# A change to a kernel

A Trainium2 kernel in raw Bass. Each change is traced through the code before it is run; then its result is given, and at the end why.

## The inputs

From the reference program:

~~~python
kernel_name = 'mk_prb_d1_jaxref_r4_a8c214'
_drawn_inputs = setup_inputs
def setup_inputs(seed: int=0):
    np.random.seed(seed)
    _w = jnp.asarray
    def _L0_attn_setup():
        import jax, jax.numpy as jnp
        import numpy as np
        LAMBDA_0 = 1.0
        EPS = 1e-06
        key = jax.random.key(seed)
        ks = jax.random.split(key, 5)
        B, T, D, H = (4, 512, 256, 128)
        x = jax.random.normal(ks[0], (B, T, D), dtype=jnp.float32)
        Wq = jax.random.normal(ks[1], (H, D), dtype=jnp.float32) * D ** (-0.5)
        Wk = jax.random.normal(ks[2], (H, D), dtype=jnp.float32) * D ** (-0.5)
        Wv = jax.random.normal(ks[3], (H, D), dtype=jnp.float32) * D ** (-0.5)
        Wo = jax.random.normal(ks[4], (D, H), dtype=jnp.float32) * H ** (-0.5)
        bq = jnp.zeros((H,), jnp.float32)
        bk = jnp.zeros((H,), jnp.float32)
        bv = jnp.zeros((H,), jnp.float32)
        bo = jnp.zeros((D,), jnp.float32)
        return {'x': x, 'Wq': Wq, 'bq': bq, 'Wk': Wk, 'bk': bk, 'Wv': Wv, 'bv': bv, 'Wo': Wo, 'bo': bo}
    _L0_attn_in = _L0_attn_setup()
    def _L0_ffn_setup():
        import jax, jax.numpy as jnp
        import numpy as np
        IN_DIM = 256
        OUT_DIM = 256
        NUM_EXPERTS = 8
        TOP_K = 2
        key = jax.random.key(seed)
        ks = jax.random.split(key, 5)
        s = 1.0 / np.sqrt(IN_DIM)
        x = jax.random.normal(ks[0], (4, 512, IN_DIM), dtype=jnp.float32)
        Wg = jax.random.uniform(ks[1], (IN_DIM, NUM_EXPERTS), jnp.float32, -s, s)
        bg = jnp.zeros((NUM_EXPERTS,), jnp.float32)
        We = jax.random.uniform(ks[2], (NUM_EXPERTS, OUT_DIM, IN_DIM), jnp.float32, -s, s)
        be = jax.random.uniform(ks[3], (NUM_EXPERTS, OUT_DIM), jnp.float32, -s, s)
        return {'x': x, 'Wg': Wg, 'bg': bg, 'We': We, 'be': be}
    _L0_ffn_in = _L0_ffn_setup()
    _d = {'L0_attn_x': _L0_attn_in['x'], 'L0_attn_Wq': _L0_attn_in['Wq'], 'L0_attn_bq': _L0_attn_in['bq'], 'L0_attn_Wk': _L0_attn_in['Wk'], 'L0_attn_bk': _L0_attn_in['bk'], 'L0_attn_Wv': _L0_attn_in['Wv'], 'L0_attn_bv': _L0_attn_in['bv'], 'L0_attn_Wo': _L0_attn_in['Wo'], 'L0_attn_bo': _L0_attn_in['bo'], 'L0_ffn_Wg': _L0_ffn_in['Wg'], 'L0_ffn_bg': _L0_ffn_in['bg'], 'L0_ffn_We': _L0_ffn_in['We'], 'L0_ffn_be': _L0_ffn_in['be']}
    _x0 = _d['L0_attn_x']
    _d['L0_attn_x'] = jax.random.normal(jax.random.fold_in(jax.random.key(seed), 1), (4, 2048, 256), dtype=_x0.dtype)
    del _x0
    return _d
def setup_inputs(seed=0):
    import zlib
    import numpy as np
    out = dict(_drawn_inputs(seed))
    spreads = {'L0_attn_bq': (0.0, 0.1),
     'L0_attn_bk': (0.0, 0.1),
     'L0_attn_bv': (0.0, 0.1),
     'L0_attn_bo': (0.0, 2.0),
     'L0_ffn_bg': (0.0, 2.0)}
    factors = {'L0_ffn_Wg': 8.0, 'L0_ffn_We': 8.0, 'L0_ffn_be': 191.986}
    for name, (base, spread) in spreads.items():
        noise = np.random.default_rng([zlib.crc32(name.encode()), seed]).standard_normal(out[name].shape)
        drawn = base * np.exp(spread * noise) if base else spread * noise
        out[name] = jnp.asarray(drawn.astype(out[name].dtype))
    for name, factor in factors.items():
        out[name] = (out[name] * factor).astype(out[name].dtype)
    return out
~~~

## The kernel

This version passes the check below. Parts that the changes do not touch are left out, as marked.

~~~python
from contextlib import ExitStack
import concourse.bass as bass
from concourse import mybir
F32 = mybir.dt.float32
F32R = mybir.dt.float32r
I32 = mybir.dt.int32
BF16 = mybir.dt.bfloat16
F16 = mybir.dt.float16
ALU = mybir.AluOpType
ACT = mybir.ActivationFunctionType
AX = mybir.AxisListType.X
P = 128
LN_EPS = 1e-5
NORM_EPS = 1e-6
BLK = 32
# ... lines 16 to 44 left out
        for engine, time in takers(job):
# ... lines 46 to 49 left out
class Tally:
    def __init__(self):
        self.n, self.at = 0, {}
    def add(self, key):
        self.n += 1
        self.at[key] = self.n
class Steps:
    def __init__(self, eng, sem):
        self.eng, self.sem, self.base, self.n = eng, sem, 0, 0
    def done(self, ins):
        ins.then_inc(self.sem, 1)
        self.n += 1
    def wait(self, but=0):
        self.eng.wait_ge(self.sem, self.base + (self.n - but))
    def loop(self, i, per):
        self.start = self.base + self.n
        self.base, self.n = self.start + i * per, 0
    def end(self, rounds, per):
        assert self.n == per, (self.n, per)
        self.base, self.n = self.start + rounds * per, 0
def build(nc, x, wqkvg, bias_row, we, be_bo, wo, out):
    B, T, D = x.shape
    H = wo.shape[0]
    E = be_bo.shape[0] - 1
    DC = D // P
    K = T // P
    NP = B * K
    N = B * T
    NQ = 3 * H + E
    HALF = P // 2
    NJ = HALF // BLK
    RANKS = 2
    QK = 4
    NQR = K // QK
    QT_TILES = QK * B
    CAP = N + P
# ... lines 86 to 96 stand in the diff
    ys_v = [t[0:N, :].rearrange("(b k p) d -> k p b d", p=P, b=B) for t in ys]
    rows = [nc.dram_tensor(f"rows{r}", [E * CAP + SPARE * P, ROW], F32, kind="Internal").ap() for r in range(RANKS)]
    v_dram = nc.dram_tensor("v_dram", [K, P, B, H], F32, kind="Internal").ap()
    CLASSES = (1, 6, K - 1)
    grades = [newton_scales(1.0 + P * k) for k in CLASSES]
    start64, scales64 = newton_scales(1.0 + HALF)
    NIT64 = len(scales64) - 1
    GROWS = B * 3 * (E + 1)
    X16 = 64.0
    NS = 8
    HALVES = 2
    def chunk_of(s, n):
        return (s + 1, s + NS)[n] if s < NS - 1 else (0, K - 1)[n]
    def pair_of(s):
        return 2 * s, 2 * s + 1
    slot_of = {chunk_of(s, n): (s, n) for s in range(NS) for n in range(2)}
    def first_of(s):
        return 0 if chunk_of(s, 0) else 1
    def grade_of(k):
        return next(c for c, most in enumerate(CLASSES) if k <= most)
    def scales_of(s, n):
        if n == HALVES:
            return scales64
        return grades[grade_of(chunk_of(s, n))][1] if chunk_of(s, n) else [1.0]
    def nit_of(s, n):
        return len(scales_of(s, n)) - 1
    def low_of(s, n):
        return nit_of(s, n) - (1 if n == HALVES else 2)
    def plan_of(s):
        plan = []
        for n in range(3):
            for it in range(nit_of(s, n)):
                kind = "low" if it < low_of(s, n) - 1 else "both" if it == low_of(s, n) - 1 else "whole"
                plan += [(n, "T", it, kind), (n, "X", it, "last" if it == nit_of(s, n) - 1 else kind)]
            if n == HALVES:
                plan += [(n, "F", 0, "")] + [(n, "V", part, "") for part in range(4)]
# ... lines 133 to 165 left out
    for i, (s, n, step, it) in enumerate(turns):
# ... lines 167 to 175 left out
        elif last:
            dve_at.add((s, n, "D", 0))
# ... lines 178 to 193 left out
        else:
            dve_at.add((s, n, "H", it))
        for q in range(NS):
            if packed[q] == i:
                act_at.add((q, HALVES, "R", 0))
                dve_at.add((q, HALVES, "I", 0))
                pool_at.add((q, HALVES, "S", 0))
                pool_at.add((q, HALVES, "L", 0))
    assert B == 4 and D == 2 * H and H == P and K == 2 * NS
    assert NJ == RANKS and NQR == 4 and N // P + E == 2 * PAIRS and 2 * SPARE == QT_TILES
    with ExitStack() as ctx:
        def sem(name):
            return ctx.enter_context(nc.semaphore(name))
        def sb_in(stack):
            return lambda name, shape, dt=F32: stack.enter_context(nc.sbuf_tensor(name, shape, dt))
        def ps_in(stack):
            return lambda name, shape: stack.enter_context(nc.psum_tensor(name, shape, F32))
        sb = sb_in(ctx)
        GR = sb("GR", [P, NP, 2 * P])
        QT = sb("QT", [P, NP, P])
        sdot = sb("sdot", [P, NP])
        RDall = sb("RDall", [P, NP])
        ident = sb("ident", [P, P])
        gates = sb("gates", [P, NP, E + 1])
        with ExitStack() as s0:
            ring0 = sb_in(s0)("ring0", [P, QT_TILES, D + 4])
        wo_hi = sb("wo_hi", [P, D], F32R)
        wo_lo = sb("wo_lo", [P, D], F32R)
        bebo4 = sb("bebo4", [GROWS, B, D], F32R)
        g_parts = sb("g_parts", [P, NP, 3, E + 1])
        wo_land = sb("wo_land", [P, D])
        be_land = sb("be_land", [GROWS, D])
        be_lo = sb("be_lo", [GROWS, D])
        be_hi = sb("be_hi", [GROWS, D], F32R)
        mask_hi = sb("mask_hi", [P, B])
        mask_lo = sb("mask_lo", [P, B])
# ... lines 230 to 235 stand in the diff
            chosen_w = sb("chosen_w", [P, NP // 2, E])
            place = sb("place", [P, NQR, RANKS, QT_TILES], I32)
            tail_place = sb("tail_place", [P, RANKS, E], I32)
            total = sb("total", [P, RANKS, E])
            token = sb("token", [P, NP], I32)
            spare_id = sb("spare_id", [P, QT_TILES], I32)
            lane = sb("lane", [P, 1])
            upto = sb("upto", [P, E, E])
            tiles_a = sb("tiles_a", [P, RANKS, E])
            tiles_b = sb("tiles_b", [P, RANKS, E])
            cum = sb("cum", [P, RANKS, E])
            cum_in = sb("cum_in", [P, RANKS, E, E])
            past = sb("past", [P, RANKS, E])
            skip = sb("skip", [P, RANKS, E])
            found = sb("found", [P, 2 * RANKS])
            table = sb("table", [P, 2 * RANKS], I32)
            twoI = sb("twoI", [P, P])
            firstI = [sb(f"firstI{c}", [P, P]) for c in range(len(CLASSES))]
            firstI64 = sb("firstI64", [P, P])
            deltaI = sb("deltaI", [P, P])
            ident16 = sb("ident16", [P, P], F16)
            before_me = sb("before_me", [P, P], BF16)
            ones = sb("ones", [P, P], BF16)
            with ExitStack() as s1:
                sb = sb_in(s1)
                ps = ps_in(s1)
                ring = [ring0, sb("ring1", [P, QT_TILES, D + 4]), ring2]
                qx = [sb(f"qx{i}", [P, B, DC, P]) for i in range(2)]
                wq = sb("wq", [P, DC, NQ])
                bias_bc = sb("bias_bc", [P, NQ])
                mean = sb("mean", [P, NP])
                rstd = sb("rstd", [P, NP])
                shift = sb("shift", [P, NP])
                qkv0 = sb("qkv0", [P, B, NQ])
                ksq = sb("ksq", [P, B, H], BF16)
                kq = sb("kq", [P, B, H], BF16)
# ... lines 272 to 295 left out
                region = sb("region", [P, E])
                region_lane = sb("region_lane", [P, E])
                taken = sb("taken", [P, RANKS, E])
                taken_new = sb("taken_new", [P, RANKS, E])
                taken16 = sb("taken16", [P, RANKS, E], BF16)
                tx = [ps(f"tx{i}", [P, B, P]) for i in range(2)]
                tu = [ps(f"tu{i}", [P, B, P]) for i in range(2)]
                qb = [ps(f"qb{i}", [P, 512]) for i in range(2)]
                psS = ps("psS", [P, B, P])
                psC = ps("psC", [P, RANKS, QT_TILES, E])
            with ExitStack() as s2f:
                sb = sb_in(s2f)
                X = [sb(f"X{i}", [P, B, P]) for i in range(NS)]
                sb("gap_f", [P, 64 + 2 * NS * P])
                Vn = [sb(f"Vn{i}", [P, B, P]) for i in range(NS)]
            with ExitStack() as s2:
                sb = sb_in(s2)
                ps = ps_in(s2)
                Xr = [sb(f"Xr{i}", [P, 2, B, P], F16)[:, 0] for i in range(NS)]
                sb("gap", [P, 64])
                Sr = [sb(f"Sr{i}", [P, B, P], F16) for i in range(NS)]
                Vr = [sb(f"Vr{i}", [P, 2, B, P], F16)[:, 0] for i in range(NS)]
                Sl = [sb(f"Sl{i}", [P, B, P], F16) for i in range(NS)]
                Fst = [t[0:HALF].rearrange("r b (h c) -> r (b h) c", h=2).rearrange("r (h b) c -> r h b c", h=2)
                       for t in Vn]
                bank = [ps(f"bank{i}", [P, B, P]) for i in range(8)]
                pA = [bank[i] for i in (0, 1, 4, 5, 6, 2, 3, 7)]
                pA2 = [t[:].rearrange("p b n -> p (b n)") for t in pA]
            ring2_flat = ring2[:].rearrange("p a n -> p (a n)")
            Sst = [ring2_flat[:, s * B * P:(s + 1) * B * P].rearrange("p (b n) -> p b n", b=B) for s in range(NS)]
            with ExitStack() as s3b:
                sb = sb_in(s3b)
                work = sb("work", [P, BLK, BLK])
                prod = sb("prod", [P, BLK, BLK])
                below = sb("below", [P, BLK, BLK])
                RD = sb("RD", [P, BLK])
# ... lines 332 to 338 stand in the diff
                pP = ps("pP", [P, B, 2 * P])
                pU = ps("pU", [P, B, 2 * P])
                pYb = ps("pYb", [P, BLK // 2, P])
                pWork = pP[:].rearrange("p b n -> p (b n)").rearrange("p (c r) -> p c r", c=BLK)
                pXs = [pYb[:, 4 * i:4 * i + 4, :].rearrange("p (t c) m -> p t c m", c=DC) for i in range(2)]
                pYs = [pYb[:, 8 + 4 * i:12 + 4 * i, :].rearrange("p (t c) m -> p t (c m)", c=DC) for i in range(2)]
            with ExitStack() as s3c:
                pYa = ps_in(s3c)("pYa", [P, BLK // 2, P])
        with ExitStack() as s4:
            sb = sb_in(s4)
            ps = ps_in(s4)
            Wst = [sb(f"Wst{i}", [P, B, P]) for i in range(2)]
            WT = sb("WT", [P, B, P])
            gst = sb("gst", [P, P])
            gT = sb("gT", [P, P], F32R)
            Vs = sb("Vs", [P, B, H])
            SD = sb("SD", [P, NP])
            upper = sb("upper", [P, P])
            PTm = sb("PTm", [P, B, P])
# ... lines 358 to 366 stand in the diff
            pM = ps("pM", [P, B, H])
            pOut = ps("pOut", [P, B, D])
            pG = ps("pG", [P, 512])
            pW = ps("pW", [P, B, P])
        weights_loaded = sem("weights_loaded")
        we_loaded = sem("we_loaded")
        consts_ready = sem("consts_ready")
        pool_step = sem("pool_step")
        dve_step = sem("dve_step")
        x_loaded = [sem(f"x_loaded{i}") for i in range(5)]
        var_ready = sem("var_ready")
        std_ready = sem("std_ready")
        rstd_ready = sem("rstd_ready")
        xn_ready = sem("xn_ready")
        xT_full = sem("xT_full")
        xT_kept = sem("xT_kept")
        uq_full = sem("uq_full")
        uq_kept = sem("uq_kept")
        qb_full = [sem(f"qb_full{i}") for i in range(2)]
        qkv_ready = sem("qkv_ready")
        squares_done = sem("squares_done")
        norm_ready = sem("norm_ready")
        u_ready = sem("u_ready")
        v_stored = [sem(f"v_stored{i}") for i in range(2)]
        gram_done = sem("gram_done")
        prefix_kept = sem("prefix_kept")
        second_ready = sem("second_ready")
        exp_ready = sem("exp_ready")
        chosen_ready = sem("chosen_ready")
        weight_ready = sem("weight_ready")
        taken_ready = sem("taken_ready")
        count_full = sem("count_full")
        place_ready = sem("place_ready")
        tail_ready = sem("tail_ready")
        labelled = sem("labelled")
        rows_out = [sem(f"rows_out{i}") for i in range(2 * QK)]
# ... lines 403 to 411 left out
        xs_loaded = [sem(f"xs_loaded{i}") for i in range(SLOTS)]
        ys_sent = [sem(f"ys_sent{i}") for i in range(SLOTS)]
# ... lines 414 to 422 left out
        y_full = sem("y_full")
# ... lines 424 to 442 left out
        vs_ready = sem("vs_ready")
        pt_full = sem("pt_full")
        pt_masked = sem("pt_masked")
        ot_full = sem("ot_full")
        ot_high = sem("ot_high")
        ot_ready = sem("ot_ready")
        m_full = sem("m_full")
        m_zeroed = sem("m_zeroed")
        m_kept = sem("m_kept")
        out_full = sem("out_full")
        in_loaded = [sem(f"in_loaded{i}") for i in range(2)]
        v_loaded = sem("v_loaded")
        in_summed = sem("in_summed")
        out_kept = sem("out_kept")
        out_ready = sem("out_ready")
        out_stored = [sem(f"out_stored{i}") for i in range(2)]
        block = ctx.enter_context(nc.Block())
        def within(g, n):
            return not isinstance(g, int) or g < n
        def grp(k):
            return bass.ds(k * B, B)
        CONSTS1 = 14
        CONSTS = 17
        def quarter(q):
            return slice(q * QT_TILES, (q + 1) * QT_TILES)
        def ring_of(k):
            return ring[k // QK % 3][:, k % QK * B:(k % QK + 1) * B, 2:2 + D]
        def columns(r):
            return slice(2 * r, 2 * r + ROW)
        def x_of(r):
            return slice(2, 2 + D) if r == 0 else slice(0, D)
        def id_of(r):
            return slice(0, 1) if r == 0 else slice(D + 1, D + 2)
        def gate_of(r):
            return slice(1, 2) if r == 0 else slice(D, D + 1)
        SENT = 16 * RANKS * B
# ... lines 479 to 484 stand in the diff
        spare_base = N
        @block.sync
        def _(sp):
            def load_x(k):
                if k >= 12:
                    sp.wait_ge(rows_out[k - 12], SENT)
                sp.dma_start(ring_of(k), x_v[k]).then_inc(x_loaded[load_group(k)[0]], 16)
            def store_v(k):
                sp.wait_ge(qkv_ready, (k + 1) * B)
                sp.dma_start(v_dram[k], qkv[k % 2][:, :, 2 * H:3 * H]).then_inc(v_stored[k % 2], 16)
            load_x(0)
            sp.dma_start(wq[:], wqkvg.rearrange("(c p) n -> p c n", p=P)).then_inc(weights_loaded, 16)
            sp.dma_start(bias_bc[:], bias_row.partition_broadcast(P)).then_inc(weights_loaded, 16)
            for k in range(1, 12):
                load_x(k)
            sp.dma_start(we_sb[:], we.rearrange("(c p) n -> p c n", p=P)).then_inc(we_loaded, 16)
            for k in range(K):
                store_v(k)
                if k + 6 >= 12 and k + 6 < K:
                    load_x(k + 6)
            sp.wait_ge(spare_ready, 1)
            for r in range(RANKS):
                sp.dma_start(rows[r][E * CAP:E * CAP + SPARE * P, :].rearrange("(u p) n -> p u n", p=P),
                             spare[:, SPARE:2 * SPARE, columns(r)]).then_inc(spare_out, 16)
            for k in range(2 * QK):
                sp.wait_ge(rows_out[k], 2 * SENT)
            sp.dma_start(wo_land[:], wo).then_inc(out_weights_loaded, 16)
            for n in range(B * 3):
                sp.dma_start(be_land[(E + 1) * n:(E + 1) * (n + 1), :], be_bo).then_inc(out_weights_loaded, 16)
            sp.wait_ge(tail_out, 16 * RANKS * E)
            sp.wait_ge(spare_out, 16 * RANKS)
            sp.wait_ge(table_ready, 1)
            sp.wait_ge(by_dve, dve_at.n)
            sp.wait_ge(by_act, act_at.n)
            for n in range(RANKS * PAIRS):
                r, slot = n // PAIRS, n % SLOTS
                if n >= SLOTS:
                    sp.wait_ge(ys_sent[slot], n // SLOTS * 32)
                for t in range(2):
# ... lines 524 to 530 stand in the diff
                    sp.wait_ge(blocks_gathered, 2 * NJ)
                if 0 <= k < K:
                    sp.dma_start(GR[:, grp(k), 0:P], v_dram[k]).then_inc(v_loaded, 16)
            def load_x_again(k, par):
                sp.dma_start(xin[par][:], x_v[k]).then_inc(in_loaded[par], 16)
            def load_ys(k, par):
                for r in range(RANKS):
                    sp.dma_start(yin[r][par][:], ys_v[r][k]).then_inc(in_loaded[par], 16)
# ... lines 539 to 549 stand in the diff
                par = k % 2
                store_out(k, par)
                if k + 2 < K:
                    load_ys(k + 2, par)
                    load_x_again(k + 2, par)
            for par in range(2):
                sp.wait_ge(out_stored[par], 16 * (K // 2))
        @block.gpsimd
        def _(pool):
            gp = nc.gpsimd
            st = Steps(pool, pool_step)
            st.done(gp.memset(ident[:], 0.0))
            st.wait()
            gp.affine_select(out=ident[:], in_=ident[:], compare_op=ALU.not_equal, fill=1.0, base=0,
                            pattern=[[-1, P]], channel_multiplier=1).then_inc(consts_ready, 1)
            st.done(gp.iota(region_int[:], pattern=[[CAP, E]], base=0, channel_multiplier=0))
            st.done(gp.iota(lane_int[:], pattern=[[0, 1]], base=0, channel_multiplier=1))
            for e in range(E):
                gp.memset(rev[:, e:e + 1], float(E - e))
            gp.memset(taken[:], 0.0)
            gp.memset(taken16[:], 0.0).then_inc(consts_ready, 1)
            st.done(gp.memset(ones[:], 1.0))
            st.done(gp.memset(before_me[:], 1.0))
            st.done(gp.memset(upto[:], 1.0))
            st.wait()
            gp.affine_select(out=before_me[:], in_=before_me[:], compare_op=ALU.is_gt, fill=0.0, base=0,
                            pattern=[[1, P]], channel_multiplier=-1).then_inc(consts_ready, 1)
            gp.affine_select(out=upto[:], in_=upto[:], compare_op=ALU.is_ge, fill=0.0, base=0,
                            pattern=[[1, E], [-1, E]], channel_multiplier=0).then_inc(consts_ready, 1)
            st.done(gp.tensor_copy(region[:], region_int[:]))
            st.done(gp.tensor_copy(lane[:], lane_int[:]))
            st.wait()
            gp.tensor_tensor(region_lane[:], region[:], lane[:].broadcast_to([P, E]), ALU.add).then_inc(consts_ready, 1)
            pool.wait_ge(consts_ready, 5)
            gp.tensor_copy(GR[:, 0:B, 0:P], ident[:].unsqueeze(1).broadcast_to([P, B, P])).then_inc(consts_ready, 1)
            st.done(gp.iota(token[:].rearrange("p (k b) -> p k b", b=B), pattern=[[P, K], [T, B]], base=0,
# ... lines 586 to 597 left out
            def label(q):
# ... lines 599 to 602 left out
                gp.tensor_copy(rows_q[:, :, 0:D + 4:D + 3].bitcast(I32),
                              token[:, quarter(q)].unsqueeze(2).broadcast_to([P, QT_TILES, 2])).then_inc(labelled, 1)
                pool.wait_ge(weight_ready, q + 1)
                gp.tensor_copy(rows_q[:, :, 1:D + 3:D + 1], weight[:, quarter(q), :]).then_inc(labelled, 1)
# ... lines 607 to 647 left out
            def send_tails():
# ... lines 649 to 652 left out
                gp.tensor_copy(spare[:, :, 0:D + 4:D + 3].bitcast(I32),
# ... lines 654 to 711 left out
                    assert sent == 2 * QT_TILES
                    for k in range(2 * QK):
                        pool.wait_ge(rows_out[k], 2 * SENT)
                    pool.wait_ge(tail_out, 16 * RANKS * E)
                    pool.wait_ge(spare_out, 16 * RANKS)
                    gp.memset(ring2_flat[:, 0:NS * B * P], 0.0).then_inc(sst_clear, 1)
            pool.wait_ge(by_dve, dve_at.n)
            pool.wait_ge(by_act, act_at.n)
            for k in range(2 * QK):
                pool.wait_ge(rows_out[k], 2 * SENT)
            st.done(gp.memset(mask_hi[:], 1.0))
            st.done(gp.memset(mask_lo[:], 1.0))
            st.wait()
            for mask, lo, hi in ((mask_hi, 0, 2), (mask_lo, 2, 3)):
                step = 3 * (E + 1)
                st.done(gp.affine_select(out=mask[:], in_=mask[:], compare_op=ALU.is_ge, fill=0.0,
                                                base=-lo * (E + 1), pattern=[[-step, B]], channel_multiplier=1))
                st.wait()
                gp.affine_select(out=mask[:], in_=mask[:], compare_op=ALU.is_ge, fill=0.0,
                                        base=hi * (E + 1) - 1, pattern=[[step, B]], channel_multiplier=-1)\
                    .then_inc(consts_ready, 1)
            st.done(gp.memset(below[:], 1.0))
            st.wait()
            gp.affine_select(out=below[:], in_=below[:], compare_op=ALU.is_gt, fill=0.0, base=0,
                            pattern=[[1, BLK], [-1, BLK]], channel_multiplier=0).then_inc(consts3, 1)
            def send_back(n):
                r, slot = n // PAIRS, n % SLOTS
                for t in range(2):
                    pool.wait_ge(ys_ready, 2 * n + t + 1)
                    gp.indirect_dma_start(
                        ys[r], bass.IndirectOffsetOnAxis(ap=xs[slot][:, t, id_of(r)].bitcast(I32), axis=0),
                        xs[slot][:, t, x_of(r)], None).then_inc(ys_sent[slot], 16)
            for j in range(NJ):
                if j:
                    pool.wait_ge(panel_full, j * K)
                for par in range(2):
# ... lines 748 to 754 stand in the diff
            st.done(gp.memset(gst[:], 0.0))
            st.wait()
            gp.affine_select(out=upper[:], in_=upper[:], compare_op=ALU.is_ge, fill=0.0, base=0,
                                    pattern=[[1, P]], channel_multiplier=-1).then_inc(consts_ready, 1)
            def stage_gates(k):
                if not (isinstance(k, int) and k == 0):
                    pool.wait_ge(gt_full, k)
                gp.tensor_copy(gst[:, 0:GROWS].rearrange("p (b f) -> p b f", b=B),
                                      g_parts[:, grp(k)].rearrange("p b a e -> p b (a e)")).then_inc(gates_staged, 1)
            def add_in(k, par, i):
                pool.wait_ge(in_loaded[par], i * 48 + 48)
                gp.tensor_tensor(xin[par][:], xin[par][:], yin[0][par][:], ALU.add).then_inc(in_summed, 1)
            pool.wait_ge(gates_split, 1)
            stage_gates(0)
            pool.wait_ge(gates_staged, 1)
            for k in range(K - 2):
                par = k % 2
                stage_gates(k + 1)
                add_in(k, par, k // 2)
                pool.wait_ge(gates_staged, k + 2)
                pool.wait_ge(in_summed, k + 1)
            stage_gates(K - 1)
            for k in (K - 2, K - 1):
                add_in(k, k % 2, K // 2 - 1)
        @block.scalar
        def _(act):
            def copy(o, i, scale=1.0):
                return nc.scalar.activation(o, i, ACT.Copy, scale=scale)
            def sqrt_var(g):
                act.wait_ge(var_ready, g + 1)
                nc.scalar.activation(std[g % 2][:], veps[g % 2][:], ACT.Sqrt).then_inc(std_ready, 1)
            def normalise(g):
                act.wait_ge(rstd_ready, g + 1)
                xt = ring_of(g)
                for t in range(B):
                    n = g * B + t
# ... lines 791 to 851 left out
            for i, (s, n, step, it) in enumerate(turns):
                nit, low = nit_of(s, n), low_of(s, n)
                if step not in ("T", "V"):
                    act.wait_ge(product, product_at.at[s, n, step, it])
                if step == "T" and it == low - 1 and n == 0:
                    act.wait_ge(product, product_at.at[s, n, step, it])
                    copy(Sr[s][:], GR[:, grp(chunk_of(s, 1)), 0:P]).then_inc(by_act, 1)
                if step == "X" and it < nit - 1:
                    x = Xr if it < low - 1 else X
                    scale = scales_of(s, n)[it + 1] * (0.5 / X16 if it == low - 1 else 1.0)
                    copy(x[s][:], pA[s][:], scale).then_inc(by_act, 1)
                    if it == nit - 2:
                        act.wait_ge(by_act, act_at.at[s, n, "E", it])
                        copy(Sl[s][:], X[s][:], X16).then_inc(by_act, 1)
                elif step == "X" and n == HALVES:
                    act.wait_ge(by_dve, dve_at.at[s, n, "D", 0])
                    copy(X[s][0:HALF, :, HALF:P], X[s][HALF:P, :, HALF:P]).then_inc(by_act, 1)
                elif step == "AU":
                    copy(Vn[s][:], pA[s][:]).then_inc(by_act, 1)
                elif step == "G":
                    copy(GR[:, grp(chunk_of(s, n)), 0:P], pA[s][:]).then_inc(by_act, 1)
                elif step == "TR":
                    copy(GR[:, grp(chunk_of(s, n)), P:2 * P], pA[s][:]).then_inc(by_act, 1)
                elif step == "F":
                    copy(Vn[s][0:HALF].rearrange("p b n -> p (b n)"), pA2[s][0:HALF]).then_inc(by_act, 1)
                for q in range(NS):
                    if packed[q] == i:
                        act.wait_ge(by_pool, pool_at.at[q, HALVES, "C", 0])
                        pack_blocks(q, Sr[q])
                if i == CHOOSE_OTHER:
                    second_weight(NQR - 1)
            def keep_xs(n):
                act.wait_ge(xsT_full, n + 1)
                if n >= 2:
                    act.wait_ge(ys_full, n - 1)
                copy(xsT[n % 2][:], pXs[n % 2]).then_inc(xsT_kept, 1)
            def weigh(n):
                r, slot = n // PAIRS, n % SLOTS
                act.wait_ge(ys_full, n + 1)
# ... lines 891 to 899 stand in the diff
                    break
                act.wait_ge(yt_ready, 2 * j * K + 4)
                def keep_panel(g):
                    act.wait_ge(panel_full, g + (j * K + 1))
                    copy(GR[:, grp(g), BLK * (j + 1):2 * P], pP[:, :, BLK * (j + 1):2 * P]).then_inc(panel_kept, 1)
                def stage_yt(g, par):
                    for h in range(2):
                        copy(YT[par][y_rows(j, h), :, y_rows(j, h)], YTs[y_rows(j, h), grp(g), :]).then_inc(yt_ready, 1)
                with act.Fori(0, K // 2 - 1) as i:
                    for par in range(2):
                        keep_panel(i * 2 + par)
                        stage_yt(i * 2 + par + 2, par)
                keep_panel(K - 2)
                keep_panel(K - 1)
            act.wait_ge(yt_ready, 2 * (NJ - 1) * K + 4)
            def stage_yt4(k, par):
                for h in range(2):
                    rows64 = y_rows(NJ - 1, h)
                    copy(YT[par][rows64, :, rows64], YTs[rows64, grp(k), :]).then_inc(yt_ready, 1)
            def keep_w(k, par, done):
                act.wait_ge(w_full, k + 1)
                if done is not None:
                    act.wait_ge(m_full, done)
                copy(Wst[par][:], pW[:]).then_inc(w_staged, 1)
            def keep_wt(k):
                act.wait_ge(wt_full, k + 1)
                copy(WT[:], pWT[:]).then_inc(wt_ready, 1)
            def keep_ot(k):
                act.wait_ge(ot_full, k + 1)
                if not (isinstance(k, int) and k == 0):
                    act.wait_ge(out_full, k)
                copy(O_hi[:], pOT[:]).then_inc(ot_high, 1)
            def keep_m(k):
                act.wait_ge(m_full, k + 1)
                copy(MT[:], pM[:]).then_inc(m_kept, 1)
            def keep_gt(k):
# ... lines 936 to 964 left out
        def _(dve):
# ... lines 966 to 976 left out
            def join_stats(g):
# ... lines 978 to 984 left out
                st.done(v.scalar_tensor_tensor(veps[g % 2][:], msum[:, :, 1], 1.0 / D, mdiff[:], ALU.mult, ALU.add))
# ... lines 986 to 1130 left out
            def make_table():
# ... lines 1132 to 1149 left out
                v.tensor_scalar(table[:, RANKS:2 * RANKS], found[:, RANKS:2 * RANKS], float(D), None, ALU.mult)
# ... lines 1151 to 1236 left out
            for j in range(NJ):
                dve.wait_ge(blocks_gathered, 2 * j + 1)
                v.tensor_copy(work[:, 0:BLK // 2], pWork[:, 0:BLK // 2])
                dve.wait_ge(blocks_gathered, 2 * j + 2)
                v.tensor_copy(work[:, BLK // 2:BLK], pWork[:, BLK // 2:BLK]).then_inc(blocks_copied, 1)
                dve.wait_ge(blocks_copied, j + 1)
                for c in range(BLK):
                    r = BLK - 1 - c
# ... lines 1245 to 1250 left out
                    st.done(v.tensor_tensor(prod[:, 0:r], work[:, c:c + 1, :].broadcast_to([P, r, BLK]),
                                            work[:, c + 1:BLK, c:c + 1].broadcast_to([P, r, BLK]), ALU.mult))
                    st.wait()
                    st.done(v.scalar_tensor_tensor(work[:, c + 1:BLK], prod[:, 0:r], RD[:, c:c + 1],
                                                   work[:, c + 1:BLK], ALU.mult, ALU.subtract, reverse1=True))
# ... lines 1256 to 1258 left out
                v.memset(work[:].rearrange("p a b -> p (a b)")[:, 0:BLK * BLK:BLK + 1], 1.0)\
                    .then_inc(blocks_factored, 1)
                for part, (c0, c1) in enumerate(Y_PARTS):
                    dve.wait_ge(y_full, len(Y_PARTS) * j + part + 1)
                    rd = int(part == 0)
                    for h in range(2):
                        if rd:
                            v.tensor_copy(RDall[y_rows(j, h)], pYa[0:BLK, 0, h * HALF:(h + 1) * HALF])
                        ins = v.tensor_copy(YTs[y_rows(j, h), :, c0:c1].rearrange("c p i -> c i p"),
                                            pYa[0:BLK, rd:rd + c1 - c0, h * HALF:(h + 1) * HALF])
                    ins.then_inc(y_kept, 1)
                dve.wait_ge(y_kept, len(Y_PARTS) * (j + 1))
# ... lines 1271 to 1275 left out
                if j == 0:
# ... lines 1277 to 1279 left out
                    def make_lt(g, par):
# ... lines 1281 to 1283 left out
                        for h in range(2):
                            rows, cols = y_rows(j, h), y_rows(j + 1, h)
                            v.tensor_tensor(LT[par][rows, :, cols], GR[rows, grp(g), cols],
                                            RDall[rows, grp(g)].unsqueeze(2).broadcast_to([BLK, B, BLK]),
                                            ALU.mult).then_inc(lt_ready, 1)
                    def update(g):
                        dve.wait_ge(update_full, g + (j * K + 1))
                        v.tensor_tensor(GR[:, grp(g), BLK:2 * P], GR[:, grp(g), BLK:2 * P],
                                        pU[:, :, BLK:2 * P], ALU.subtract).then_inc(update_done, 1)
# ... lines 1293 to 1301 left out
            dve.wait_ge(ys_ready, 2 * RANKS * PAIRS)
# ... lines 1303 to 1318 left out
            def finish(k, par, i):
# ... lines 1320 to 1325 left out
                v.tensor_tensor(obuf[par][:], obuf[par][:], xin[par][:], ALU.add).then_inc(out_ready, 1)
# ... lines 1327 to 1348 left out
        def _(pe):
# ... lines 1350 to 1440 left out
            for i, (s, n, step, it) in enumerate(turns):
# ... lines 1442 to 1469 left out
                elif step == "AU":
                    pe.wait_ge(uq_kept, 2 * K)
                    if nit:
                        pe.wait_ge(by_dve, dve_at.at[s, n, "D", 0])
# ... lines 1474 to 1511 left out
            def xs_transpose(n):
                r, slot = n // PAIRS, n % SLOTS
                pe.wait_ge(xs_loaded[slot], 32 * (n // SLOTS + 1))
                if n >= 2:
                    pe.wait_ge(xsT_kept, n - 1)
                at = x_of(r).start
                for t in range(2):
                    for c in range(DC):
                        ins = tr(pXs[n % 2][:, t, c], xs[slot][:, t, at + c * P:at + (c + 1) * P], ident[:])
                ins.then_inc(xsT_full, 1)
            def experts(n):
                r = n // PAIRS
                pe.wait_ge(xsT_kept, n + 1)
                if n >= 2:
                    pe.wait_ge(ys_ready, 2 * (n - 1))
                for t in range(2):
                    j = 2 * (n % PAIRS) + t
                    at = pe.value_load(table[j:j + 1, RANKS + r:RANKS + r + 1], min_val=0, max_val=(E - 1) * D)
                    for c in range(DC):
                        ins = mm(pYs[n % 2][:, t], xsT[n % 2][:, t, c], we_sb[:, c, bass.ds(at, D)],
                                 start=(c == 0), stop=(c == DC - 1))
                ins.then_inc(ys_full, 1)
            def y_transpose(j, part):
                if part == 0:
                    pe.wait_ge(blocks_factored, j + 1)
                    tr(pYa[0:BLK, 0], RD[:], ident[:])
                elif part:
                    pe.wait_ge(y_kept, len(Y_PARTS) * j + part)
                c0, c1 = Y_PARTS[part]
                for c in range(c0, c1):
                    ins = tr(pYa[0:BLK, c - c0 + (part == 0)], work[:, c], ident[:])
                ins.then_inc(y_full, 1)
            pe.wait_ge(by_dve, dve_at.n)
            pe.wait_ge(by_act, act_at.n)
            for j in range(NJ):
                if j:
                    pe.wait_ge(update_done, j * K)
                    pe.wait_ge(panel_kept, j * K)
                for c in range(BLK):
                    for h in range(2):
                        at = HALF * h + BLK * j
                        ins = mm(pWork[HALF * h:HALF * (h + 1), c], GR[:, :, at + c], ident[:, at:at + BLK],
# ... lines 1554 to 1569 stand in the diff
                    break
                c0 = BLK * (j + 1)
                def panel(g, par, seen):
                    pe.wait_ge(yt_ready, g * 2 + (2 * j * K + 2))
                    if seen:
                        pe.wait_ge(panel_kept, g + j * K)
                    for b in range(B):
                        ins = mm(pP[:, b, c0:2 * P], YT[par][:, b], prob(g, b, slice(0, P), slice(c0, 2 * P)),
                                 start=True, stop=True)
                    ins.then_inc(panel_full, 1)
                def trail(g, par, seen):
                    pe.wait_ge(lt_ready, g * 2 + (2 * j * K + 2))
                    if seen:
                        pe.wait_ge(update_done, g + j * K)
                    for b in range(B):
                        ins = mm(pU[:, b, c0:2 * P], LT[par][:, b], prob(g, b, slice(0, P), slice(c0, 2 * P)),
                                 start=True, stop=True)
                    ins.then_inc(update_full, 1)
                panel(0, 0, False)
                panel(1, 1, True)
                trail(0, 0, False)
                panel(2, 0, True)
                trail(1, 1, True)
                with pe.Fori(1, K // 2 - 1) as i:
                    for par in range(2):
                        g = i * 2 + par
                        panel(g + 1, 1 - par, True)
                        trail(g, par, True)
                panel(K - 1, 1, True)
                trail(K - 2, 0, True)
                trail(K - 1, 1, True)
            def q_of(k, b):
                return QT[:, bass.ds(k * B + b, 1), :].squeeze(1)
            def w_transpose(k, par):
                pe.wait_ge(w_staged, k + 1)
                for b in range(B):
# ... lines 1606 to 1644 left out
            pe.wait_ge(ys_ready, 2 * RANKS * PAIRS)
            def last_panel(k, par, seen):
                pe.wait_ge(yt_ready, k * 2 + (2 * (NJ - 1) * K + 2))
# ... lines 1648 to 1676 left out
def kernel(**inputs):
# ... lines 1678 to 1681 left out
    E, O, D = a["L0_ffn_We"].shape
    arrays = {
# ... lines 1684 to 1686 left out
        "we": a["L0_ffn_We"].transpose(2, 0, 1).reshape(D, E * O),
# ... lines 1688 to 1701 left out
~~~

## The check

Each version is built for the chip and then run in the instruction-level simulator with its race detector on. The run must end, and the outputs must be finite and agree with the reference within bounds. A version can fail by a data race, a semaphore race, a deadlock, NaN or inf, wrong values, a read of memory that it has not written, or a refusal by the build. The simulator fills memory that was never written with NaN and refuses most reads of bytes that still belong to an earlier tile.

## Change 1, to the kernel above

~~~diff
--- before.py
+++ after.py
@@ -86,11 +86,13 @@
     SPARE = E
     PAIRS = (N // P + E) // 2
     ROW = D + 2
-    SLOTS = 8
+    SLOTS = 12
+    MAIN_SLOTS = 8
+    FIRST_PAIRS = 42
     BIG = 8388608.0
     Y_PARTS = ((0, 10), (10, 21), (21, 32))
-    Y_AFTER = 23
-    V_AFTER = SLOTS + 2
+    Y_AFTER = 26
+    V_AFTER = SLOTS
     x_v = x.rearrange("b (k p) d -> k p b d", p=P)
     out_v = out.rearrange("b (k p) d -> k p b d", p=P)
     ys = [nc.dram_tensor(f"ys{r}", [N + 2 * SPARE * P, D], F32, kind="Internal").ap() for r in range(RANKS)]
@@ -230,6 +232,8 @@
         with ExitStack() as sm:
             sb = sb_in(sm)
             we_sb = sb("we_sb", [P, DC, E * D])
+            with ExitStack() as sw:
+                xs_more = [sb_in(sw)(f"xs{i}", [P, 2, ROW]) for i in range(MAIN_SLOTS, SLOTS)]
             ring2 = sb("ring2", [P, QT_TILES, D + 4])
             chosen = sb("chosen", [P, RANKS, NP, E], BF16)
             weight = sb("weight", [P, NP, RANKS])
@@ -332,7 +336,7 @@
                 YTs = sb("YTs", [P, NP, BLK])
                 YT = [sb(f"YT{i}", [P, B, P]) for i in range(2)]
                 LT = [sb(f"LT{i}", [P, B, P]) for i in range(2)]
-                xs = [sb(f"xs{i}", [P, 2, ROW]) for i in range(SLOTS)]
+                xs = [sb(f"xs{i}", [P, 2, ROW]) for i in range(MAIN_SLOTS)] + xs_more
                 xsT = [sb(f"xsT{i}", [P, 2, DC, P]) for i in range(2)]
             with ExitStack() as s3:
                 ps = ps_in(s3)
@@ -358,9 +362,9 @@
             MT = sb("MT", [P, B, H])
             O_hi = sb("O_hi", [P, B, P], F32R)
             O_lo = sb("O_lo", [P, B, P], F32R)
-            xin = [sb(f"xin{i}", [P, B, D]) for i in range(2)]
             yin = [[sb(f"yin{r}_{i}", [P, B, D]) for i in range(2)] for r in range(RANKS)]
             obuf = [sb(f"obuf{i}", [P, B, D]) for i in range(2)]
+            xin = [sb(f"xin{i}", [P, B, D]) for i in range(2)]
             pWT = ps("pWT", [P, B, P])
             pPT = ps("pPT", [P, B, P])
             pOT = ps("pOT", [P, B, P])
@@ -479,6 +483,10 @@
         def load_group(k):
             return ((0, 1), (1, 1), (2, 2), (2, 2), (3, 4), (3, 4), (3, 4), (3, 4), (4, 4), (4, 4), (4, 4), (4, 4),
                     (0, 2), (1, 2), (2, 4), (2, 4))[k]
+        def pairs_of(j):
+            return range(FIRST_PAIRS) if j == 0 else range(FIRST_PAIRS, RANKS * PAIRS)
+        def uses(s):
+            return len(range(s, RANKS * PAIRS, SLOTS))
         def y_rows(j, h):
             return slice(HALF * h + BLK * j, HALF * h + BLK * (j + 1))
         spare = ring[2]
@@ -524,7 +532,7 @@
                     j = 2 * (n % PAIRS) + t
                     at = sp.value_load(table[j:j + 1, r:r + 1], min_val=0, max_val=E * CAP + (SPARE - 1) * P)
                     sp.dma_start(xs[slot][:, t], rows[r][bass.ds(at, P), :]).then_inc(xs_loaded[slot], 16)
-                k = n - PAIRS - V_AFTER
+                k = n - FIRST_PAIRS - V_AFTER
                 if k == 0:
                     sp.wait_ge(v_stored[0], 16 * K // 2)
                     sp.wait_ge(v_stored[1], 16 * K // 2)
@@ -539,11 +547,11 @@
             def store_out(k, par):
                 sp.wait_ge(out_ready, k + 1)
                 sp.dma_start(out_v[k], obuf[par][:]).then_inc(out_stored[par], 16)
+            sp.wait_ge(y_full, len(Y_PARTS) * NJ)
             for k in range(2):
                 load_x_again(k, k)
             for s in range(SLOTS):
-                sp.wait_ge(ys_sent[s], RANKS * PAIRS // SLOTS * 32)
-            sp.wait_ge(y_full, len(Y_PARTS) * NJ)
+                sp.wait_ge(ys_sent[s], uses(s) * 32)
             load_ys(0, 0)
             load_ys(1, 1)
             for k in range(K):
@@ -748,7 +756,7 @@
                     gp.tensor_copy(YT[par][:], ident[:].unsqueeze(1).broadcast_to([P, B, P])).then_inc(yt_blank, 1)
                     if j == 0:
                         gp.memset(LT[par][:], 0.0).then_inc(lt_blank, 1)
-                for n in range(j * PAIRS, (j + 1) * PAIRS):
+                for n in pairs_of(j):
                     send_back(n)
             pool.wait_ge(ys_full, RANKS * PAIRS)
             st.done(gp.memset(upper[:], 1.0))
@@ -891,9 +899,10 @@
                 for t in range(2):
                     copy(xs[slot][:, t, x_of(r)], pYs[n % 2][:, t], xs[slot][:, t, gate_of(r)]).then_inc(ys_ready, 1)
             for j in range(NJ):
-                keep_xs(j * PAIRS)
-                for n in range(j * PAIRS, (j + 1) * PAIRS):
-                    if n + 1 < (j + 1) * PAIRS:
+                pairs = pairs_of(j)
+                keep_xs(pairs[0])
+                for n in pairs:
+                    if n + 1 in pairs:
                         keep_xs(n + 1)
                     weigh(n)
                 if j == NJ - 1:
@@ -1554,16 +1563,19 @@
                                  start=True, stop=True)
                     if c % (BLK // 2) == BLK // 2 - 1:
                         ins.then_inc(blocks_gathered, 1)
+                    if c == BLK // 2 - 1:
+                        for n in pairs_of(j)[0:2]:
+                            xs_transpose(n)
                 pe.wait_ge(blocks_copied, j + 1)
                 if j == 0:
                     pe.wait_ge(we_loaded, 16)
                     pe.wait_ge(table_ready, 1)
-                xs_transpose(j * PAIRS)
-                for n in range(j * PAIRS, (j + 1) * PAIRS):
-                    if n + 1 < (j + 1) * PAIRS:
+                pairs = pairs_of(j)
+                for n in pairs:
+                    if n + 1 in pairs[2:]:
                         xs_transpose(n + 1)
                     experts(n)
-                    part = n - j * PAIRS - Y_AFTER
+                    part = n - pairs[0] - Y_AFTER
                     if 0 <= part < len(Y_PARTS):
                         y_transpose(j, part)
                 if j == NJ - 1:
~~~

### Trace

1. The hunks in order.
- Constants: SLOTS 8→12, MAIN_SLOTS 8, FIRST_PAIRS 42, Y_AFTER 26, V_AFTER 12.
- `xs_more`: four buffers in a closed stack `sw` between `we_sb` and `ring2`.
- `xs`: eight buffers in `s3b` plus `xs_more`.
- `xin` moves behind `yin` and `obuf` in `s4`.
- `pairs_of`, `uses` are new.
- Sync: V loads start at n = 54; the `y_full` wait now stands before `load_x_again`; final `ys_sent` waits use `uses(s)*32`.
- GpSimd, ScalarE and TensorE loops follow `pairs_of(j)`.
- TensorE: two `xs_transpose` calls move into the gather, after c = 15.

2. Counts. N = 8192 and E = 8, so PAIRS = 36 and there are 72 pairs. `pairs_of(0)` is 0..41, `pairs_of(1)` is 42..71. `uses(s)` is 6 for every s, so the final wait is 192, which is six pairs of two DMAs at 16. The reuse wait for n = 12 is 32, for n = 42 (slot 6) is 96, for n = 71 (slot 11) is 160. Each equals exactly the sends of the earlier pairs in that slot.

3. Can TensorE hang in the gather? At j = 0 it needs `xs_loaded` for pairs 0 and 1. Sync loads them after `table_ready`, `by_dve`, `by_act` and the row stores, none of which needs the second half of this gather. At j = 1, `xs_transpose(43)` needs `xsT_kept` ≥ 42, which ScalarE gives by `keep_xs(41)`. Loads 42 and 43 need the sends of 30 and 31, issued by GpSimd before `panel_full`. Sync stops on `blocks_gathered` ≥ 4 only at n = 54, behind loads 42 and 43. No cycle.

4. Order of the ping-pong. TensorE runs X0, X1, E0, X2, E1; `n + 1 in pairs[2:]` gives 2..41, then 44..71, each once. ScalarE runs keep 0, keep 1, weigh 0, keep 2. X2 waits `xsT_kept` ≥ 1, keep 2 waits `ys_full` ≥ 1, E2 waits `ys_ready` ≥ 2. Every reuse of `pXs`, `xsT` and `pYs` is covered.

5. Could the transposes collide with the gather's PSUM? `pP` is banks 0-1, `pU` 2-3, `pYb` 4-7. `pXs` is banks 4 and 5; DVE copies `pWork` from bank 0 meanwhile. Different banks. Earlier users of banks 4-5 are closed by TensorE's waits on `by_dve` and `by_act`.

6. Y transposes run at offsets 26..28: n = 26..28 and n = 68..70, inside both ranges. V loads cover k = 0..15 at n = 54..69. The `blocks_gathered` wait puts them behind the last gather's reads of columns 0:P, and TensorE entered that gather after `panel_kept` and `update_done`.

7. First use of `xs_more`. Bytes relative to the start of `sm`: `we_sb` is 2·2048·4 = 16384 B, so `xs8` starts at 16384. Each is 2·258·4 = 2064 B; the four end at 24688, inside `ring2` (16384..33024). `ring2` serves as ring, as `spare` and as `Sst`. Sync waits `rows_out`, `tail_out`, `spare_out`, `by_dve` and `by_act` before the first load. The last `Sst` consumers feed products that those tallies cover, as far as the printed lines show; the pack and its pool steps are left out.

8. Last use of `xs_more`, against `s4`, which starts at the same byte since `sm` is closed. `Wst` to 4096, `WT` 6144, `gst` 6656, `gT` 7168, `Vs` 9216, `SD` 9472, `upper` 9984, `PTm` 12032, `MT` 14080, `O_hi` 16128, `O_lo` 18176, `yin` 34560, `obuf` 42752, `xin` 50944.

9. Is the moved `xin` (42752..50944) safe? It falls on `work`, `prod` and the first bytes of `below`: the printed `sm` tensors end near 42592. The new position of `sp.wait_ge(y_full, len(Y_PARTS) * NJ)` puts the x loads behind TensorE's last read of `work`, which itself followed `blocks_factored`. `yin` overlaps `xs_more` from 18176 and is loaded only after all twelve `ys_sent` waits. Both close.

10. `O_lo` occupies 16128..18176 and `xs8` 16384..18448, so 1792 B are shared. Before the change `O_lo` lay over the end of `we_sb` and the start of `ring2`, both idle by then. Who still reads `xs8`? Slot 8 serves n = 8, 20, 32, 44, 56, 68. `send_back(68)` issues two indirect DMAs with source `xs[slot][:, t, x_of(r)]`, `.then_inc(ys_sent[slot], 16)`. Their end is seen at `ys_sent[8]` = 192.

11. Which engine waits on that before `O_lo` is first written? ScalarE writes `O_hi` after `ot_full`, and `O_lo` is its companion under `ot_ready`. The printed waits towards that tail are DVE's and TensorE's `wait_ge(ys_ready, 2 * RANKS * PAIRS)`, and GpSimd's `wait_ge(ys_full, RANKS * PAIRS)` before `upper`. `ys_ready` marks the weighing into `xs`, not the end of the send. GpSimd's program order proves issue only; the Trainium skill's DMA page says the full completion count is what shows a transfer done.

12. Could a path through Sync close it? The only printed wait for slot 8's last use is Sync's, followed by `load_ys`, `in_loaded`, `add_in` and `in_summed`, which feed `finish`. `finish(0)` needs the output product, which itself needs `O_lo` of chunk 0. So the first `O_lo` write comes before `finish(0)`, which that path feeds. `v_loaded` and the first two x loads do not pass through the final `ys_sent` waits. The line writing `O_lo` is left out, yet the old layout gave no cause for a `ys_sent` wait there and the diff adds none.

13. Weighing. Pair schedule, counts, banks and the `xin` move hold. The open place is `O_lo` over `xs8` while the sends of pair 68 may still be reading: a write after read between a compute engine and a DMA with no completion wait between. In time the DMA probably ends first, so values would hold, but the race detector judges order. A data race is the forecast, with residual doubt from the omitted lines.

Verdict before the run: it fails with a data race (chance of passing: 30 in 100).

### Result

The version failed with a data race.

~~~text
RaceCondition: Single-core race (core 0)
WRITE(O_lo) without proper synchronization with prior op READ(xs8) that updates ys_sent8 to 176, but this WRITE only waited on ys_sent8 >= 160. The prior op is SDMA packets on SWDGE queue 0 (qPoolDynamic) engines 0,1,2,3,4,5,6,7,8,9,10,11,12,13,14,15 (#280 on engine 0).
Prior Instruction I-3662 :  PL DMACopy out=[dt.float32@ys1_set:[[256, 10240], [1, 256]]] in=[dt.float32@xs8_set:[[516, 128], [1, 256]], dt.int32@xs8_set+257:[[516, 128], [1, 1]], R[Pool_last_index_3660]] queue=qPoolDynamic mode=Copy oob_is_err=True cce_op=AluOpType.bypass single_packet=False ant_dge_precooked=False  update:S[ys_sent8]+=16
Current Instruction I-7531 : DVE TensorTensor wait:S[ot_high]>=1 out=[dt.float32r@O_lo_set:[[512, 128], [1, 512]]] in=[dt.float32@pOT_set:[[512, 128], [1, 512]], dt.float32@O_hi_set:[[512, 128], [1, 512]]] op=AluOpType.subtract  update:S[ot_ready]++1
~~~

## Trying a fix

Steps 10 to 12 found it: the read of `xs8` is pair 68's first send, taking `ys_sent8` from 160 to 176, while DVE's `O_lo` write holds only 160. DVE needs 192, `uses(MAIN_SLOTS) * 32`, beside its `ys_ready` wait; slots 9 to 11 meet only `yin`, which Sync guards.

~~~diff
--- before.py
+++ after.py
@@ -1310,4 +1310,5 @@
             dve.wait_ge(v_loaded, 16 * K)
             dve.wait_ge(ys_ready, 2 * RANKS * PAIRS)
+            dve.wait_ge(ys_sent[MAIN_SLOTS], uses(MAIN_SLOTS) * 32)
             v.memset(pM[:], 0.0).then_inc(m_zeroed, 1)
             v.memset(MT[:], 0.0).then_inc(m_zeroed, 1)
~~~

Slot 8 receives exactly twelve increments of 16, so the wait for 192 covers both sends of pair 68 before DVE reaches `O_lo`. Those sends need only `ys_ready`, already complete at that point, so no cycle arises. No space or bank changes. What remains is a later overlap hidden by the first, such as `obuf` over the old `table` bytes, which `ys_ready` should order, and that the `O_lo` line likely follows this wait. Chance of passing: 86 in 100.

The patched version passed the check.

The run confirms that waiting for 192 before the `O_lo` write closes the race, and that the added wait makes no deadlock; the patched version was not run on a chip. It cures the fault and keeps the whole layout. It gives up the overlap of slot 8's last sends with any DVE work between the new wait and the `O_lo` write. That the write follows the wait was called likely, resting on left-out lines, and the pass bears it out. The pass does not prove each hunk alone.

## Why change 1 failed

The rule is the one on the Trainium skill's DMA page: only the full completion count shows a transfer done. The wait for 160 belongs to the reuse of the slot by pair 68, and covers the five pairs before it, not pair 68's own sends.

Before the change no `xs` send buffer lay under `O_lo`, so no `ys_sent` wait was needed there.

A chip has the same unordered pair: a late send could store overwritten rows in `ys1`. Whether timing would ever let it is not run.

The trace in hindsight. The forecast was right. Steps 10 to 12 decided it, and they hold. Step 11 left the writer of `O_lo` open; the message shows a DVE subtract behind `ot_high`. Step 12 rested on that left-out line and on `finish(0)` needing the product. Step 7 rested on left-out pack and pool steps; the patched version keeps `xs_more` inside `ring2`, so its pass supports that closure in the simulator. Step 13's "the DMA probably ends first" is a guess that no run tests. The pass also supports the schedule, bank and `xin` closures.

To carry over. When a buffer read by an outgoing DMA moves under another phase's tensors, list every tensor over its bytes and find, for each first write, a path from the send's full completion count; a wait that guards one overlaid tensor does not by itself guard its neighbour.
